# A change to a kernel

A Trainium2 kernel in raw Bass. Each change is traced through the code before it is run; then its result is given, and at the end why.

## The kernel

This version passes the check below. Parts that the changes do not touch are left out, as marked.

~~~python
import numpy as np
import concourse.bass as bass
from concourse import mybir
from contextlib import ExitStack
F32 = mybir.dt.float32
F32R = mybir.dt.float32r
BF16 = mybir.dt.bfloat16
F16 = mybir.dt.float16
I32 = mybir.dt.int32
ALU = mybir.AluOpType
ACT = mybir.ActivationFunctionType
AX = mybir.AxisListType
P = 128
# ... lines 14 to 16 left out
DH = P // H
HG = 4
# ... lines 19 to 23 left out
BLK = 256
# ... lines 25 to 46 left out
GT = 4
# ... lines 48 to 104 left out
NSTILL = max(b for b, (kind, _) in enumerate(ORDER) if kind == "s") + 1
# ... lines 106 to 132 left out
def spread_constants():
    c = np.zeros((P, D_N), np.float32)
    k, f = np.arange(P), np.arange(P)
    for t in range(GT):
# ... lines 137 to 139 left out
                if h // HG == b // 3:
                    at = (t * 6 + b) * 32 + t * HG + h % HG
                    c[r, [at, at + 16]] = 1.0
        src = 32 * (f // 32) + HG * t + f % 32 // DH
        c[:, D_X + t * P:D_X + (t + 1) * P] = k[:, None] == src[None, :]
    return c
def after(eng, sem, count):
    if isinstance(count, int) and count <= 0:
        return
    eng.wait_ge(sem, count)
def live(n):
    return 0 <= n < NGRP
W_K0 = 4
W_Q0 = W_K0 + P
W_HEAD = W_Q0 + P
W_V0 = W_HEAD
W_O0 = W_V0 + P
W_R0 = W_O0 + P
W_Q1 = W_R0 + E
W_K1 = W_Q1 + P
W_V1 = W_K1 + P
W_P1 = W_V1 + P
W_R1 = W_P1 + P
W_N = W_R1 + E
def build(nc, a, out):
    ctx = ExitStack()
    with ctx:
        sems = {}
        def S(name):
            if name not in sems:
                sems[name] = ctx.enter_context(nc.semaphore(name))
            return sems[name]
        def sb(name, shape, dt=F32):
            return ctx.enter_context(nc.sbuf_tensor(name, shape, dt))
        x_sb = sb("x_sb", [P, NT, P])
        xa = sb("xa", [P, NT, TOPK, ROW])
        ids = sb("ids", [P, NPAIR], I32)
        w_all = sb("w_all", [P, NWB * WMAX])
        w_blk = [w_all[:, i * WMAX:(i + 1) * WMAX] for i in range(NWB)]
        w_sh = sb("w_sh", [P, WSC])
        sb2 = sb("sb2", [P, 1])
        cst = sb("cst", [P, K_N])
        wa = sb("wa", [P, W_N])
        wq0, wk0, wv0, wo0 = (wa[:, i:i + P] for i in (W_Q0, W_K0, W_V0, W_O0))
        wq1, wk1, wv1, wp1 = (wa[:, i:i + P] for i in (W_Q1, W_K1, W_V1, W_P1))
        wr = [wa[:, i:i + E] for i in (W_R0, W_R1)]
        qk_col = wa[:, 0:4]
        bias = sb("bias", [P, 6, P])
        rb = sb("rb", [P, E])
        tri = sb("tri", [P, P], BF16)
        pairm = sb("pairm", [P, P], BF16)
        same = sb("same", [P, P], BF16)
# ... lines 192 to 197 stand in the diff
        sm = [sb(f"sm{i}", [P, NCK * P]) for i in range(2)]
        kf4 = sb("kf4", [P, GT * NK])
        rden = sb("rden", [P, P])
        rdx = sb("rdx", [P, GT * P])
        cxm = sb("cxm", [P, 3, GT * H])
        lent = [sb(f"lent{i}", [P, 1024])[:] for i in range(2)]
        lg = sb("lg", [P, NT, E])
        lg2 = sb("lg2", [P, CT, E])
        eqs = sb("eqs", [P, CT, E])
        top = sb("top", [P, TOPK, CT])
        first = sb("first", [P, TOPK, CT])
        high_ = [sb(f"high{i}", [P, CT], I32) for i in range(2)]
        oh = sb("oh", [P, NT, TOPK, E], BF16)
        delta = [sb(f"delta{i}", [P, CT]) for i in range(2)]
        exd = [sb(f"exd{i}", [P, CT]) for i in range(2)]
        wsum = sb("wsum", [P, CT])
        gate = [xa[:, :, c, P + 1:P + 2].rearrange("p t o -> p (t o)") for c in range(TOPK)]
        csum = sb("csum", [P, NCH, P], BF16)
        cnt = sb("cnt", [1, E])
        cnt_i = sb("cnt_i", [1, E], I32)
        til_i = sb("til_i", [1, 2, E], I32)
        til = sb("til", [1, 2, E])
        upto = sb("upto", [1, 2, E, E])
        cum = sb("cum", [1, 2, E])
        excess = sb("excess", [1, 1])
        split = sb("split", [1, E])
        edge = sb("edge", [1, 2, E + 1])
        whole = sb("whole", [1, E])
        base = sb("base", [1, 2, E])
        tail_i = sb("tail_i", [1, E], I32)
        tail = sb("tail", [1, E])
        posn = sb("posn", [P, TOPK * CT, E])
        slot = sb("slot", [P, TOPK * CT])
        slot_i = sb("slot_i", [P, NPAIR], I32)
        inside = sb("inside", [1, 2, NSLOT, E])
        index = sb("index", [1, 2, NSLOT])
        spare = sb("spare", [1, 2, NSLOT])
        e_i = sb("e_i", [1, 3, 2 * NSLOT], I32)
        erow = sb("erow", [1, 3, 2 * NSLOT])
        mark = sb("mark", [1, 1])
        low_i = sb("low_i", [1, len(SETS) * NYB], I32)
        low = sb("low", [1, len(SETS) * NYB])
        pre = sb("pre", [1, len(SETS)])
        until = sb("until", [1, len(SETS)])
        below = sb("below", [1, len(SETS), NYB * NQ])
        xr = [sb(f"xr{i}", [P, 2, ROW]) for i in range(NXR)]
        xT = [sb(f"xT{i}", [P, BLK]) for i in range(2)]
        hg = [sb(f"hg{i}", [P, NC0, BLK]) for i in range(2)]
        hT = [sb(f"hT{i}", [P, NC1, BLK]) for i in range(2)]
        ysb = [sb(f"ysb{i}", [P, 2, P]) for i in range(NYB)]
        xeT_all = sb("xeT_all", [P, NT * P])
        hS = [sb(f"hS{i}", [P, GT * P]) for i in range(4)]
# ... lines 250 to 257 left out
        xn0, xnT0, oT0, xeT0 = lent[0][:, 0:512], lent[0][:, 512:1024], lent[1][:, 0:512], lent[1][:, 512:1024]
# ... lines 259 to 270 left out
        table = sb("table", [1, 1])
        pairs = [ctx.enter_context(nc.psum_tensor(f"pair{i}", [P, 1024], F32)) for i in range(4)]
        bank = [p[:, i * 512:(i + 1) * 512] for p in pairs for i in range(2)]
# ... lines 274 to 302 left out
        def _(sp):
# ... lines 304 to 400 left out
        def _(pool):
# ... lines 402 to 404 left out
            g.memset(ones_row[:], 1.0).then_inc(S("pool_const"), 1)
# ... lines 406 to 413 left out
            def link(ins):
                links[0] += 1
                ins.then_inc(S("pool_link"), 1)
                pool.wait_ge(S("pool_link"), links[0])
            def inverse_std(l, w, name, u):
                pool.wait_ge(S(f"{name}_var"), NGRP * l + u + 1)
                if name == "ln" and l == 0:
                    after(pool, S("xn_ready0"), u)
# ... lines 422 to 442 left out
            def attention0():
                def residual_bias(u):
                    pool.wait_ge(S("xn_ready0"), u + 1)
                    pool.wait_ge(S("bias0_ready"), 1)
                    xg = x_sb[:, GT * u:GT * (u + 1), :]
                    g.tensor_tensor(xg, xg, bias[:, 0, :].unsqueeze(1).to_broadcast([P, GT, P]), ALU.add)\
                        .then_inc(S("x_bias0"), 1)
                def keys(u):
                    pool.wait_ge(S("kf_ready"), u + 1)
                    after(pool, S("s_done"), 2 * GT * (u - 1))
                    for t in range(GT):
                        last = g.tensor_tensor(kblk[u % 2][t].rearrange("p (h k) -> p h k", h=HG),
                                               kf4[:, t * NK:(t + 1) * NK].unsqueeze(1).to_broadcast([P, HG, NK]),
                                               cst[:, K_H4:K_REV].unsqueeze(2).to_broadcast([P, HG, NK]), ALU.mult)
                    last.then_inc(S("kblk_ready"), 1)
                for v in range(-1, NGRP):
# ... lines 459 to 470 left out
                    if v == -1:
                        g.tensor_copy(kvm_all[:].rearrange("p (t c) -> p t c", t=NT)[:, :, P + H:KVC],
                                      cst[:, K_H16:K_H4].unsqueeze(1).to_broadcast([P, NT, H])).then_inc(S("kvm_const"), 1)
                    if live(v - 3):
                        scatter(0, v - 3, 4, 6)
                    if live(v - 2):
                        gate_exp(0, v - 2)
                    if live(v - 3):
                        scatter(0, v - 3, 6, NPS)
                    if live(v - 1):
                        inverse_std(0, 1, "lne", v - 1)
                residual_bias(U_LAST)
                scatter(0, U_LAST - 2, 0, 4)
                inverse_std(0, 1, "lne", U_LAST)
                gate_exp(0, U_LAST - 1)
                scatter(0, U_LAST - 2, 4, NPS)
                scatter(0, U_LAST - 1, 0, 2)
                gate_exp(0, U_LAST)
                scatter(0, U_LAST - 1, 2, NPS)
                scatter(0, U_LAST, 0, NPS)
            def attention1():
                for u in range(-2, NGRP + 2):
                    if live(u + 1):
                        inverse_std(1, 0, "ln", u + 1)
                    if live(u - 2):
                        scatter(1, u - 2, 3, NPS)
                    if live(u - 1):
                        gate_exp(1, u - 1)
                        scatter(1, u - 1, 0, 3)
                    if live(u):
                        inverse_std(1, 1, "lne", u)
            def results(l):
                for u in range(l * NB, (l + 1) * NB):
                    pool.wait_ge(S("y_ready"), u + 1)
                    for t in range(tiles_of(u)):
                        g.indirect_dma_start(y_dram[l], bass.IndirectOffsetOnAxis(
                            ap=xr[u % NXR][:, t, P:P + 1].bitcast(I32), axis=0), ysb[u % NYB][:, t, :], None)\
                            .then_inc(S(f"y_out{u % NYB}"), 16)
            def rows_sorted(l):
                pool.wait_ge(S("xs_padded"), 16 * (l + 1) * E)
                pool.wait_ge(S(f"rows{l}"), TOPK * 16 * NT)
                g.memset(mark[:], 0.0).then_inc(S("sorted"), 1)
            attention0()
            rows_sorted(0)
            results(0)
            attention1()
            rows_sorted(1)
            results(1)
        @block.scalar
        def _(act):
            s_ = nc.scalar
            def first_row(i, n):
                act.dma_start(bias[:, i, :], a[n].partition_broadcast(P)).then_inc(S("bias_in0"), 16)
            act.dma_start(wa[:, 0:W_HEAD], a["wa"][:, 0:W_HEAD]).then_inc(S("head_in"), 16)
            act.dma_start(cst[:], a["cst"]).then_inc(S("cst_in"), 16)
            act.dma_start(wa[:, W_HEAD:W_N], a["wa"][:, W_HEAD:W_N]).then_inc(S("wa_in"), 16)
# ... lines 527 to 533 stand in the diff
            def normed(w, t, dst, src):
                return s_.activation(dst, src, ACT.Identity, bias=nmr4[w][:, t:t + 1], scale=rstd4[w][:, t:t + 1])
            def keep_input(l, u):
                act.wait_ge(S("lne_norm"), NGRP * l + u + 1)
                for t in range(GT):
                    last = normed(1, t, xa[:, GT * u + t, :, 0:P],
                                  x_sb[:, GT * u + t, :].unsqueeze(1).to_broadcast([P, TOPK, P]))
                last.then_inc(S(f"xe_ready{l}"), 1)
            def norm_input(l, u, dst):
# ... lines 543 to 548 stand in the diff
                r = act.value_load(tail_i[0:1, k:k + 1], min_val=0, max_val=(E - 1) * PITCH + NTOK)
                act.dma_start(xs_dram[l][bass.ds(r, P), :], a["pads"][k * P:(k + 1) * P, :]).then_inc(S("xs_padded"), 16)
            def context_values(g):
                act.wait_ge(S("cx_vals"), g + 1)
                copy_out(kvm(g)[0:NK, :, 0:P], bank[2 + g % 2][0:NK, :].rearrange("k (t d) -> k t d", t=GT))\
                    .then_inc(S("cx_v"), 1)
            def context_exp(g):
                act.wait_ge(S("cx_sub"), g + 1)
                s_.activation(cxk[g][0:NK, :], cxk[g][0:NK, :], ACT.Exp).then_inc(S("cx_exp"), 1)
            def attention0():
                def exps(T, gs):
                    for gr in gs:
                        G = NG * T + gr
                        act.wait_ge(S("t_done"), G + 1)
                        after(act, S("pvd_done"), T - 1)
                        after(act, S("pvn_done"), T - 1)
                        n = unit_columns(gr)
                        s_.activation(pT[T % 2][gr][:, 0:n], bank[2 + gr % 2][:, 0:n], ACT.Exp, scale=SCALE)\
                            .then_inc(S("exp_done"), 1)
                def kept_turned(u):
                    act.wait_ge(S("xeT_done0"), u + 1)
                    copy_out(xeT0, bank[kept_bank(u)][:]).then_inc(S("xeT_ready0"), 1)
                def input_turned(u):
                    act.wait_ge(S("xnT_done0"), u + 1)
                    copy_out(xnT0, bank[7][:]).then_inc(S("xnT_ready0"), 1)
                def expanded(u):
                    act.wait_ge(S("rdx_done"), u + 1)
                    copy_out(rdx[:], bank[rdx_bank(u)][:]).then_inc(S("rdx_ready"), 1)
                def key_features(u):
                    act.wait_ge(S("k_done"), u + 1)
                    after(act, S("kblk_ready"), u)
                    s_.activation(kf4[:], bank[7][:, 0:GT * NK], ACT.Identity, bias=qk_col[:, 1:2])\
                        .then_inc(S("kf_ready"), 1)
                def values_kept(u):
                    act.wait_ge(S("v_done"), u + 1)
                    after(act, S("vm_ready"), vm_count(u - 1))
                    if u == 2:
                        act.wait_ge(S("vm_ready_a"), 16 * NVA)
                    copy_out(value_stage(u), bank[7 if u else 5][0:NK, :]).then_inc(S("v_kept"), 1)
                def queries(u):
                    act.wait_ge(S("q_done0"), u + 1)
                    after(act, S("s_done"), 2 * GT * (u - 1))
                    s_.activation(qT4[u % 2][:], bank[7][:], ACT.Identity, bias=qk_col[:, 0:1])\
                        .then_inc(S("qT_ready"), 1)
                def first_values():
                    act.wait_ge(S("v_kept"), 1)
                    blocks = w_all[:, 0:GT * VB].rearrange("p (x c) -> p x c", c=VB // 2)
                    stage = value_stage(0).rearrange("k (x c) -> k x c", c=P // 2)
                    for h, k0, k1, r0, col in value_pieces()[NVP - NVA:]:
                        act.dma_start(blocks[r0:r0 + k1 - k0, :, col:col + DH], stage[k0:k1, :, h * DH:(h + 1) * DH])\
                            .then_inc(S("vm_ready_a"), 16)
                for T in range(-GT, NT):
# ... lines 601 to 617 left out
                    if s == 1 and live(v + 1):
                        norm_input(0, v + 1, xn0)
# ... lines 620 to 639 left out
            def routed(l):
                nc_ = (NC0, NC1)[l]
                bcol = (B0, B1)[l]
                def up(u):
                    k, w, n = u % 2, w_blk[u % NWB], tiles_of(u) * P
                    for c in range(nc_):
                        src = chunk(bank[2 * k + c // 2], c % 2, BLK)[:, 0:n]
                        act.wait_ge(S("up_done"), 2 * u + c // 2 + 1)
                        if l == 0:
                            after(act, S("h_ready"), NC0 * (u - 2) + c + 1)
                            s_.activation(hg[k][:, c, 0:n], src, ACT.Silu, bias=w[:, bcol + c:bcol + c + 1])\
                                .then_inc(S("silu_done"), 1)
                        else:
                            after(act, S("down_done"), u - 1)
                            s_.activation(hT[k][:, c, 0:n], src, ACT.Gelu, bias=w[:, bcol + c:bcol + c + 1])\
# ... lines 655 to 659 left out
            def attention1():
                def gelu(u, k):
                    i = (16 * (u - 1) - 8 + k) // 2
                    if 0 <= i < NC1S * NGRP:
# ... lines 664 to 666 left out
                        s_.activation(hS[i % 4][:], bank[4 + i % 2][:], ACT.Gelu, bias=w_sh[:, col:col + 1])\
# ... lines 668 to 671 left out
                def shared_out(u):
# ... lines 673 to 676 left out
                    s_.activation(yS[u % 2][:], bank[6][:], ACT.Identity, bias=sb2[:], scale=1.0 / NSH)\
                        .then_inc(S("sy_ready"), 1)
                for u in range(-1, NGRP + 2):
# ... lines 680 to 687 left out
                    if live(u):
                        act.wait_ge(S("f_sub"), u + 1)
                        s_.activation(e4, qb4, ACT.Exp).then_inc(S("f_exp"), 1)
# ... lines 691 to 717 left out
        def _(dve):
            v = nc.vector
            links = [0]
            def link(ins):
                links[0] += 1
                ins.then_inc(S("route"), 1)
                dve.wait_ge(S("route"), links[0])
            def choose(l, c, k):
                ts = slice(c * CT, (c + 1) * CT)
                def over_e(ap):
                    return ap.unsqueeze(2).to_broadcast([P, CT, E])
                rev = cst[:, K_REV:K_LE].unsqueeze(1).to_broadcast([P, CT, E])
                if k == 0:
                    after(dve, S("delta"), NCH * l + c)
                    src = lg[:, ts, :]
                else:
                    src = lg2[:]
                    link(v.scalar_tensor_tensor(src, oh[:, ts, 0, :], -BIG, lg[:, ts, :], ALU.mult, ALU.add))
                link(v.reduce_max(top[:, k, :], src, AX.X))
                link(v.tensor_tensor(eqs[:], src, over_e(top[:, k, :]), ALU.is_equal))
# ... lines 738 to 745 left out
            def sums(l, c):
                n = NPS * E
                dve.wait_ge(S("colsum"), NCH * l + c + 1)
                v.tensor_copy(csum[0:n, c, :], rank_bank(l)[0:n, 0:1].to_broadcast([n, P])).then_inc(S("csum"), 1)
# ... lines 750 to 758 left out
            def slots(l, c):
# ... lines 760 to 766 left out
                link(v.tensor_tensor(posn[:, 0:n, :], rank_bank(l)[:, 0:n * E].rearrange("p (c e) -> p c e", e=E),
                                     cst[:, K_BASE:K_N].unsqueeze(1).to_broadcast([P, n, E]), ALU.add))
# ... lines 769 to 776 left out
            def block_list(l):
# ... lines 778 to 783 left out
                link(v.tensor_tensor(upto[:], til[:].unsqueeze(2).to_broadcast([1, 2, E, E]),
# ... lines 785 to 787 left out
                link(v.tensor_tensor(split[:], cum[:, 0, :], excess[:].to_broadcast([1, E]), ALU.min))
                link(v.tensor_tensor(edge[:, 0, 1:E + 1], cum[:, 0, :], split[:], ALU.subtract))
                link(v.tensor_tensor(edge[:, 1, 1:E + 1], cum[:, 1, :], split[:], ALU.add))
                def over_slots(ap):
                    return ap.unsqueeze(2).to_broadcast([1, 2, NSLOT, E])
                link(v.tensor_tensor(index[:], cst[0:1, K_INDEX:K_SPARE].rearrange("p (k i) -> p k i", k=2),
                                     edge[:, :, E:E + 1].to_broadcast([1, 2, NSLOT]), ALU.add))
                link(v.tensor_tensor(inside[:], over_slots(edge[:, :, 0:E]),
                                     index[:].unsqueeze(3).to_broadcast([1, 2, NSLOT, E]), ALU.is_le))
# ... lines 797 to 801 left out
                link(v.tensor_tensor(base[:], cst[0:1, K_BASE:K_N].unsqueeze(1).to_broadcast([1, 2, E]), edge[:, :, 0:E],
# ... lines 803 to 812 left out
            def low_counts(l):
                n = len(SETS)
                link(v.tensor_tensor(until[:], pre[:], edge[:, 0, E - 1:E].to_broadcast([1, n]), ALU.add))
                link(v.tensor_tensor(below[:, :, NSTILL:NB], index[:, 0, ISTILL:NBIG].unsqueeze(1)
                                     .to_broadcast([1, n, NB - NSTILL]),
                                     until[:].unsqueeze(2).to_broadcast([1, n, NB - NSTILL]), ALU.is_lt))
                link(v.reduce_sum(low[:].rearrange("p (i k) -> p i k", i=n),
                                  below[:].rearrange("p i (j k) -> p i k j", k=NYB), AX.X))
                done = cst[0:1, K_DONE + l * NYB:K_DONE + (l + 1) * NYB].unsqueeze(1).to_broadcast([1, n, NYB])
# ... lines 822 to 824 left out
            def routed(l):
# ... lines 826 to 841 left out
                def outputs(u):
# ... lines 843 to 846 left out
                    v.tensor_tensor(y, bank[4 + u % 2][:, 0:n * P].rearrange("p (t d) -> p t d", t=n),
                                    w_blk[u % NWB][:, ycol:ycol + P].unsqueeze(1).to_broadcast([P, n, P]), ALU.add)\
                        .then_inc(S("y_sum"), 1)
                    dve.wait_ge(S("y_sum"), u + 1)
                    v.tensor_tensor(y, y, xr[u % NXR][:, 0:n, P + 1:P + 2].to_broadcast([P, n, P]), ALU.mult)\
# ... lines 852 to 884 left out
            def context_shift(g):
# ... lines 886 to 889 left out
                v.tensor_tensor(heads(cxk[g][0:NK, :]), k, cxm[0:NK, 0, :].unsqueeze(2).to_broadcast([NK, GT * H, DH]),
                                ALU.subtract).then_inc(S("cx_sub"), 1)
            def context_soft(g, step):
# ... lines 893 to 899 left out
                if step == 2:
                    v.tensor_tensor(cx, cx, cxm[0:NK, 2, :].unsqueeze(2).to_broadcast([NK, GT * H, DH]), ALU.mult)\
                        .then_inc(S("cx_soft"), 1)
            def context_kept(g):
# ... lines 904 to 907 left out
                v.tensor_tensor(kv[:, :, :, 0:P], got[:, :, :, 0:P],
                                cst[:, K_BD:K_H16].unsqueeze(1).unsqueeze(1).to_broadcast([P, 2, 2, P]), ALU.mult)
                v.tensor_tensor(kv[:, :, :, P:P + H],
                                cst[:, K_H16:K_H4].unsqueeze(1).unsqueeze(1).to_broadcast([P, 2, 2, H]),
                                got[:, :, :, P:P + 1].to_broadcast([P, 2, 2, H]), ALU.mult).then_inc(S("kvm_ready"), 1)
            def attention0():
                def score(ab):
                    return pairs[0][:].rearrange("q (b c) -> q b c", b=2)[:, :, 0:HG * NK]\
                        .rearrange("q b (h k) -> q b h k", h=HG)
                def score_max(T, ab):
                    dve.wait_ge(S("s_done"), 2 * T + ab + 1)
                    link(v.reduce_max(smax[ab][:].rearrange("q (b h) -> q b h", b=2), score(ab), AX.X))
                def score_sub(T, ab):
                    after(dve, S("t_done"), NG * (T - 1) + 2 * ab + 2)
                    v.tensor_tensor(sm[ab][:, 0:SPAN].rearrange("q (b h k) -> q b h k", b=2, k=NK), score(ab),
                                    smax[ab][:].rearrange("q (b h) -> q b h", b=2).unsqueeze(3)
                                    .to_broadcast([P, 2, HG, NK]), ALU.subtract).then_inc(S("s_sub"), 1)
                def tiles(u):
                    return x_sb[:, GT * u:GT * (u + 1), :]
                def inverse_sums(u):
                    dve.wait_ge(S("pvd_done"), GT * (u + 1))
                    v.reciprocal(rden[:], bank[5][:, 0:P]).then_inc(S("rden"), 1)
                def logits(u):
                    dve.wait_ge(S("logit_done0"), u + 1)
                    v.tensor_copy(lg[:, GT * u:GT * (u + 1), :], bank[logit_bank(u)][:, 0:GT * E].rearrange("p (t e) -> p t e", e=E))\
                        .then_inc(S("lg_ready0"), 1)
                    dve.wait_ge(S("lg_ready0"), u + 1)
                def output(u):
                    dve.wait_ge(S("rdx_ready"), u + 1)
                    dve.wait_ge(S("pvn_done"), GT * (u + 1))
                    v.tensor_tensor(oT0, bank[4][:], rdx[:], ALU.mult).then_inc(S("o_ready0"), 1)
                def residual(u):
                    dve.wait_ge(S("proj_done0"), u + 1)
                    dve.wait_ge(S("x_bias0"), u + 1)
                    v.tensor_tensor(tiles(u), tiles(u), bank[proj_bank(u)][:].rearrange("p (t d) -> p t d", t=GT), ALU.add)\
                        .then_inc(S("x_added0"), 1)
                    dve.wait_ge(S("x_added0"), u + 1)
                def first_window(v_, s):
                    if s == 0 and live(v_ - 3):
                        gates(0, v_ - 3)
                    if s == 1 and live(v_ - 2):
                        logits(v_ - 2)
                    if s == 2 and live(v_ - 2):
                        choose(0, v_ - 2, 0)
                    if s == 3 and live(v_ - 1):
                        residual(v_ - 1)
                def second_window(v_, s):
                    if s == 0 and live(v_ - 3):
                        slots(0, v_ - 3)
                    if s == 0 and live(v_ - 1):
                        inverse_sums(v_ - 1)
                    if s == 1 and live(v_ - 1):
                        output(v_ - 1)
                    if s == 2 and live(v_ - 2):
                        choose(0, v_ - 2, 1)
                    if s == 3 and live(v_ - 2):
                        sums(0, v_ - 2)
                    if s == 3 and live(v_ - 1):
                        moments(0, 1, "lne", v_ - 1)
# ... lines 967 to 972 stand in the diff
                v.memset(ones_b[:], 1.0).then_inc(S("dve_const"), 1)
                link(v.memset(edge[:], 0.0))
                link(v.memset(pre[:], 0.0))
                link(v.memset(below[:], 0.0))
                v.tensor_copy(tri[:], cst[:, K_TRI:K_PAIR]).then_inc(S("dve_const"), 1)
                v.tensor_copy(pairm[:], cst[:, K_PAIR:K_SAME]).then_inc(S("dve_const"), 1)
                v.tensor_copy(same[:], cst[:, K_SAME:K_BD]).then_inc(S("dve_const"), 1)
                dve.wait_ge(S("head_in"), 16)
                v.tensor_copy(rden[:], qk_col[:, 2:3].to_broadcast([P, P])).then_inc(S("bv_wide"), 1)
                dve.wait_ge(S("kvm_const"), 1)
                for T in range(-GT, NT):
                    v_, s = divmod(T, GT)
                    if live(v_):
                        score_max(T, 0)
                        score_sub(T, 0)
                    first_window(v_, s)
                    if live(v_):
                        score_max(T, 1)
                        score_sub(T, 1)
                    second_window(v_, s)
                    if T == -2:
                        dve.wait_ge(S("bv_done"), 1)
                        dve.wait_ge(S("bias_in0"), 32)
                        v.tensor_tensor(bias[:, 0, :], bank[6][:, 0:P], bias[:, 1, :], ALU.add)\
                            .then_inc(S("bias0_ready"), 1)
                inverse_sums(U_LAST)
                gates(0, U_LAST - 2)
                slots(0, U_LAST - 2)
                output(U_LAST)
                v.tensor_copy(rden[:], qk_col[:, 3:4].to_broadcast([P, P])).then_inc(S("bv_wide"), 1)
                residual(U_LAST)
                moments(0, 1, "lne", U_LAST)
                logits(U_LAST - 1)
                choose(0, U_LAST - 1, 0)
                choose(0, U_LAST - 1, 1)
                sums(0, U_LAST - 1)
                context_shift(0)
                gates(0, U_LAST - 1)
                slots(0, U_LAST - 1)
                context_shift(1)
                logits(U_LAST)
                choose(0, U_LAST, 0)
                choose(0, U_LAST, 1)
                sums(0, U_LAST)
                context_shift(2)
                region_tails(0)
                block_list(0)
                context_shift(3)
                gates(0, U_LAST)
                slots(0, U_LAST)
                for g in range(4, NGRP):
# ... lines 1024 to 1034 left out
            def attention1():
                def over_d(ap):
                    return ap.unsqueeze(2).to_broadcast([P, GT * H, DH])
# ... lines 1038 to 1043 left out
                def with_bias(u):
                    dve.wait_ge(S("xn_ready1"), u + 1)
                    v.tensor_tensor(tiles(u), tiles(u), bias[:, 5, :].unsqueeze(1).to_broadcast([P, GT, P]), ALU.add)\
                        .then_inc(S("x_bias1"), 1)
                def query(u):
                    dve.wait_ge(S("q1_done"), u + 1)
                    link(v.tensor_tensor(qb4.rearrange("p (t d) -> p t d", t=GT),
                                         bank[1][:].rearrange("p (t d) -> p t d", t=GT),
                                         bias[:, 2, :].unsqueeze(1).to_broadcast([P, GT, P]), ALU.add))
                    link(v.reduce_max(fmax4[:], heads(qb4), AX.X))
                    v.tensor_tensor(heads(qb4), heads(qb4), over_d(fmax4[:]), ALU.subtract).then_inc(S("f_sub"), 1)
                def logits(u):
                    dve.wait_ge(S("logit_done1"), u + 1)
                    link(v.tensor_tensor(lg[:, GT * u:GT * (u + 1), :],
                                         bank[1][:, 0:GT * E].rearrange("p (t e) -> p t e", e=E),
                                         rb[:].unsqueeze(1).to_broadcast([P, GT, E]), ALU.add))
                def output(u):
                    def by_tile(ap):
                        return ap.rearrange("p (t h d) -> p t h d", t=GT, d=DH)
                    def over(a, b):
                        return frec4[:, :, a:b].unsqueeze(3).to_broadcast([P, GT, H, DH])
# ... lines 1065 to 1128 left out
        def _(pe):
            mm = nc.tensor.matmul
            def one(out_, l_, r_):
                return mm(out_, l_, r_, start=True, stop=True)
            def turn(out_, in_):
                return nc.tensor.transpose(out_, in_, ident)
            oh2 = oh[:].rearrange("p t c e -> p (t c e)")
            def column_sums(l, c):
                n = NPS * E
                pe.wait_ge(S("delta"), NCH * l + c + 1)
                after(pe, S("csum"), NCH * l + c - 1)
                one(rank_bank(l)[0:n, 0:1], oh2[:, c * n:(c + 1) * n], ones_b[:]).then_inc(S("colsum"), 1)
            def ranks(l, c):
                n = NPS * E
                pe.wait_ge(S("csum"), NCH * l + c + 1)
                after(pe, S("slots"), NCH * l + c - 1)
                o_ = rank_bank(l)[:, 0:n]
                mm(o_, tri[:], oh2[:, c * n:(c + 1) * n], start=True, stop=False)
                for k in range(c):
                    mm(o_, csum[0:n, k, :], same[0:n, 0:n], start=False, stop=False)
                mm(o_, csum[0:n, c, :], pairm[0:n, 0:n], start=False, stop=True).then_inc(S("ranks"), 1)
                if c == NCH - 1:
                    for k in range(NCH):
                        last = mm(bank[4 - l][:, 0:E], csum[0:n, k, :], same[0:n, 0:E], start=(k == 0),
                                  stop=(k == NCH - 1))
                    last.then_inc(S("counts"), 1)
            def context_values(g):
                after(pe, S("cx_v"), g - 1)
                for t in range(GT):
                    at = (GT * g + t) * NK
                    last = one(bank[2 + g % 2][0:NK, t * P:(t + 1) * P], ctx_all[:, at:at + NK], wv1)
                last.then_inc(S("cx_vals"), 1)
            def context_keys(g):
                after(pe, S("cx_sub"), g - 1)
                mm(bank[g % 2][0:NK, :], ones_row[:, 0:NK], bias[0:1, 3, :].unsqueeze(1).to_broadcast([1, GT, P]),
                   start=True, stop=False)
                for t in range(GT):
                    at = (GT * g + t) * NK
                    last = mm(bank[g % 2][0:NK, t * P:(t + 1) * P], ctx_all[:, at:at + NK], wk1,
                              start=False, stop=(t == GT - 1))
                last.then_inc(S("cx_keys"), 1)
            def keep_clock(n, b):
                for _ in range(n):
                    one(bank[b][:], ident, cst[:, 0:512])
            def context_product(g):
                pe.wait_ge(S("cx_soft"), g + 1)
                after(pe, S("kvm_ready"), g - 1)
                for t in range(GT):
                    at = t // 2 * 512 + t % 2 * (P + 1)
                    last = one(pairs[2 + g % 2][:, at:at + P + 1], cxk[g][0:NK, t * P:(t + 1) * P],
                               kvm(g)[0:NK, t, 0:P + 1])
                last.then_inc(S("kvp_done"), 1)
# ... lines 1181 to 1190 stand in the diff
                        pe.wait_ge(S("qT_ready"), u + 1)
                        pe.wait_ge(S("kblk_ready"), u + 1)
                    after(pe, S("s_sub"), 2 * T + ab)
                    for i in range(2):
                        r = slice(32 * (2 * ab + i), 32 * (2 * ab + i) + 32)
                        last = one(bank[i][:, 0:HG * NK], tile(qT4[u % 2], t)[r, :], kblk[u % 2][t][r, :])
                    last.then_inc(S("s_done"), 1)
                def turns(T, gs):
                    for gr in gs:
                        G = NG * T + gr
                        pe.wait_ge(S("s_sub"), 2 * T + gr // 2 + 1)
                        after(pe, S("exp_done"), G - 1)
                        for i in range(unit_columns(gr) // P):
                            last = turn(tile(bank[2 + gr % 2], i), tile(sm[gr // 2], 3 * (gr % 2) + i))
                        last.then_inc(S("t_done"), 1)
                def weights_of(T, gr, i):
                    c = chunk_of(3 * (gr % 2) + i)
                    return tile(pT[T % 2][gr // 2 * 2 + c // 3], c % 3)
                def weighted(T):
                    u, t = divmod(T, GT)
                    pe.wait_ge(S("exp_done"), NG * (T + 1))
                    if t == 0:
                        pe.wait_ge(S("vm_ready"), vm_count(u + 1))
                        if u == 0:
                            pe.wait_ge(S("vm_ready_a"), 16 * NVA)
                        after(pe, S("o_ready0"), u)
                    for i in range(3):
                        for gr in range(NG):
                            r = slice(32 * gr, 32 * gr + 32)
                            at = (gr * 3 + i) * 32
                            last = mm(tile(bank[4], t)[r, :], vm(u, t)[:, at:at + 32], weights_of(T, gr, i),
                                      start=(i == 0), stop=(i == 2))
                    last.then_inc(S("pvn_done"), 1)
                def summed(T):
                    u, t = divmod(T, GT)
                    if T == 0:
                        pe.wait_ge(S("dcst_in"), 16)
                    if t == 0:
                        after(pe, S("rden"), u)
                    pe.wait_ge(S("exp_done"), NG * (T + 1))
                    for i in range(3):
                        for gr in range(NG):
                            r = slice(32 * gr, 32 * gr + 32)
                            at = (t * 6 + gr % 2 * 3 + i) * 32
                            last = mm(bank[5][r, 0:P], dcst[:, at:at + 32], weights_of(T, gr, i),
                                      start=(t == 0 and i == 0), stop=(t == GT - 1 and i == 2))
                    last.then_inc(S("pvd_done"), 1)
                def logits(u):
                    pe.wait_ge(S("xeT_ready0"), u + 1)
                    for t in range(GT):
                        last = one(bank[logit_bank(u)][:, t * E:(t + 1) * E], tile(xeT0, t), wr[0])
                    last.then_inc(S("logit_done0"), 1)
                def expand(u):
                    pe.wait_ge(S("rden"), u + 1)
                    if u != U_LAST:
                        after(pe, S("lg_ready0"), u)
                    for t in range(GT):
                        last = one(tile(bank[rdx_bank(u)], t), dcst[:, D_X + t * P:D_X + (t + 1) * P], rden[:])
                    last.then_inc(S("rdx_done"), 1)
                def kept_turned(u):
                    pe.wait_ge(S("xe_ready0"), u + 1)
                    if u != U_LAST:
                        after(pe, S("slots"), u)
                    for t in range(GT):
                        last = turn(tile(bank[kept_bank(u)], t), xa[:, GT * u + t, 0, 0:P])
                    last.then_inc(S("xeT_done0"), 1)
                def keys(u):
                    after(pe, S("qT_ready"), u)
                    if u == 0:
                        pe.wait_ge(S("head_in"), 16)
                    pe.wait_ge(S(f"ctx_in{min(u, NEARLY)}"), 16)
                    one(bank[7][:, 0:GT * NK], wk0, ctx_all[:, u * GT * NK:(u + 1) * GT * NK])\
                        .then_inc(S("k_done"), 1)
                def values(u):
                    pe.wait_ge(S("kf_ready"), u + 1)
                    if u == 0:
                        pe.wait_ge(S("wa_in"), 16)
                    for t in range(GT):
                        at = (GT * u + t) * NK
# ... lines 1270 to 1281 stand in the diff
                def project(u):
                    pe.wait_ge(S("o_ready0"), u + 1)
# ... lines 1284 to 1297 stand in the diff
                        input_turned(v + 1)
                    if s == 3 and live(v - 2):
                        after(pe, S("x_added0"), v)
                        column_sums(0, v - 2)
                    if T > 0 and s > 1:
                        weighted(T - 1)
                    if T > 0 and s == 0:
                        summed(T - 1)
                    if 0 <= T + 1 < NT:
# ... lines 1307 to 1312 stand in the diff
                        summed(T - 1)
                    if s == 0 and live(v - 2):
                        kept_turned(v - 2)
                    if s == 0 and live(v + 1):
                        keys(v + 1)
                    if s == 1 and live(v + 1):
# ... lines 1319 to 1332 stand in the diff
                pe.wait_ge(S("s_sub"), 2 * NT)
                pe.wait_ge(S("bias_in0"), 32)
                context_keys(0)
                kept_turned(U_LAST - 1)
                project(U_LAST)
                logits(U_LAST - 1)
                context_keys(1)
                context_values(0)
                context_values(1)
                column_sums(0, U_LAST - 1)
                ranks(0, U_LAST - 1)
                kept_turned(U_LAST)
                context_values(2)
                logits(U_LAST)
                context_keys(2)
                context_values(3)
                pe.wait_ge(S("slots"), U_LAST)
                column_sums(0, U_LAST)
                ranks(0, U_LAST)
                pe.wait_ge(S("bv_wide"), 2)
                one(bank[5][:, 0:P], rden[:], wp1).then_inc(S("bv_done"), 1)
                for g in range(3, NGRP):
                    context_keys(g)
                    if live(g + 1):
                        context_values(g + 1)
            def routed(l):
                nc_ = (NC0, NC1)[l]
                nu = UP // P
                u0, u1 = l * NB, (l + 1) * NB
                def h_count(u):
                    return NC0 * NB * l + nc_ * (u - u0)
                def turn_x(u):
                    pe.wait_ge(S(f"xr_in{u % NXR}"), 16 * (u // NXR + 1))
                    after(pe, S("xT_ready"), u)
                    for t in range(tiles_of(u)):
                        last = turn(bank[6][:, t * P:(t + 1) * P], xr[u % NXR][:, t, 0:P])
                    last.then_inc(S("xT_done"), 1)
                def up(u):
                    k, w, n = u % 2, w_blk[u % NWB], tiles_of(u) * P
                    pe.wait_ge(S("xT_ready"), u + 1)
                    pe.wait_ge(S(f"w_in{u % NWB}"), 16 * (u // NWB + 1))
                    after(pe, S("h_ready"), h_count(max(u - 1, u0)))
                    for c in range(nu):
                        last = one(chunk(bank[2 * k + c // 2], c % 2, BLK)[:, 0:n], chunk(w, c, P), xT[k][:, 0:n])
                        if c % 2 == 1:
                            last.then_inc(S("up_done"), 1)
                def down(u):
                    k, w = u % 2, w_blk[u % NWB]
                    after(pe, S("y_sum"), u - 1)
                    pe.wait_ge(S("h_ready"), h_count(u + 1))
                    for t in range(tiles_of(u)):
                        for c in range(nc_):
# ... lines 1385 to 1406 left out
            def attention1():
                def tile(ap, t):
                    return ap[:, t * P:(t + 1) * P]
# ... lines 1410 to 1415 left out
                def shared_up(i):
# ... lines 1417 to 1420 left out
                    one(bank[4 + i % 2][:], w_sh[:, s * B1 + c * P:s * B1 + (c + 1) * P],
# ... lines 1422 to 1431 left out
                def shared_turn(u):
# ... lines 1433 to 1435 left out
                    for t in range(GT):
                        last = turn(tile(bank[7], t), tile(yS[u % 2], t))
                    last.then_inc(S("sT_done"), 1)
                def turns(src, name):
                    for t in range(GT):
                        last = turn(tile(bank[0], t), src(t))
# ... lines 1442 to 1446 left out
                def query(u):
                    pe.wait_ge(S("xnT_ready1"), u + 1)
                    after(pe, S("x_added1"), u)
                    for t in range(GT):
                        last = one(tile(bank[1], t), tile(xnT4, t), wq1)
# ... lines 1452 to 1459 left out
                def logits(u):
                    pe.wait_ge(S("xeT_ready1"), u + 1)
                    for t in range(GT):
                        last = one(bank[1][:, t * E:(t + 1) * E], tile(xeT_all, GT * u + t), wr[1])
                    last.then_inc(S("logit_done1"), 1)
                def values(u):
# ... lines 1466 to 1468 left out
                    for t in range(GT):
                        last = one(nums[:, t, 0:KVC], tile(eT4, t), kvm_all[:, (GT * u + t) * KVC:(GT * u + t + 1) * KVC])
# ... lines 1471 to 1474 left out
                def project(u):
                    pe.wait_ge(S("oT_ready1"), u + 1)
                    for t in range(GT):
                        last = one(tile(bank[1], t), tile(oT4, t), wp1)
# ... lines 1479 to 1564 left out
~~~

## The check

Each version is built for the chip and then run in the instruction-level simulator with its race detector on. The run must end, and the outputs must be finite and agree with the reference within bounds. A version can fail by a data race, a semaphore race, a deadlock, NaN or inf, wrong values, a read of memory that it has not written, or a refusal by the build. The simulator fills memory that was never written with NaN and refuses most reads of bytes that still belong to an earlier tile.

## Change 1, to the kernel above

~~~diff
--- before.py
+++ after.py
@@ -192,6 +192,7 @@
         ones_b = sb("ones_b", [P, 1], BF16)
         ones_row = sb("ones_row", [1, P])
         ident = cst[:, K_ID:K_TRI]
+        warm = sb("warm", [P, P])
         kvm_all = sb("kvm_all", [P, NT * KVC])
         wide = [sb(f"wide{g}", [P, 512]) for g in range(NG)]
         smax = [sb(f"smax{i}", [P, 2 * HG]) for i in range(2)]
@@ -527,7 +528,7 @@
             first_row(1, "bo0")
             first_row(3, "bk1")
             act.wait_ge(S("pool_const"), 8)
-            s_.activation(table[:], ones_row[:, 0:1], ACT.Exp).then_inc(S("table"), 1)
+            s_.activation(table[:], ones_row[:, 0:1], ACT.Exp)
             act.wait_ge(S("head_in"), 16)
             def copy_out(dst, src):
                 return s_.activation(dst, src, ACT.Copy)
@@ -543,6 +544,8 @@
                 act.wait_ge(S("ln_norm"), NGRP * l + u + 1)
                 for t in range(GT):
                     last = normed(0, t, dst[:, t * P:(t + 1) * P], x_sb[:, GT * u + t, :])
+                    if l == 0 and u == 0 and t < GT - 1:
+                        last.then_inc(S("xn_tile"), 1)
                 last.then_inc(S(f"xn_ready{l}"), 1)
             def tail_rows(l, k):
                 act.wait_ge(S("tails"), l + 1)
@@ -967,6 +970,7 @@
                     if s == (3 if v_ < 0 else 1) and live(v_ + 2):
                         dve.wait_ge(S(f"x_in{min(v_ + 2, NEARLY)}"), 16)
                         moments(0, 0, "ln", v_ + 2)
+                link(v.memset(warm[:], 0.0))
                 dve.wait_ge(S("x_in0"), 16)
                 moments(0, 0, "ln", 0)
                 dve.wait_ge(S("cst_in"), 16)
@@ -1181,10 +1185,9 @@
             def attention0():
                 def tile(ap, t):
                     return ap[:, t * P:(t + 1) * P]
-                def turns4(b, src, name):
-                    for t in range(GT):
-                        last = turn(tile(bank[b], t), tile(src, t))
-                    last.then_inc(S(name), 1)
+                def busy(n, reps, b=3):
+                    for _ in range(n):
+                        one(bank[b][:, 0:reps * P], warm[:], warm[:].unsqueeze(1).to_broadcast([P, reps, P]))
                 def score(T, ab):
                     u, t = divmod(T, GT)
                     if t == 0 and ab == 0:
@@ -1270,12 +1273,17 @@
                         last = one(tile(bank[7 if u else 5], t)[0:NK, :], ctx_all[:, at:at + NK], wv0)
                     last.then_inc(S("v_done"), 1)
                 def input_turned(u):
-                    pe.wait_ge(S("xn_ready0"), u + 1)
                     if u == 0:
                         pe.wait_ge(S("cst_in"), 16)
                     else:
                         pe.wait_ge(S("v_kept"), u + 1)
-                    turns4(7, xn0, "xnT_done0")
+                    for t in range(GT):
+                        if u == 0 and t < GT - 1:
+                            pe.wait_ge(S("xn_tile"), t + 1)
+                        else:
+                            pe.wait_ge(S("xn_ready0"), u + 1)
+                        last = turn(tile(bank[7], t), tile(xn0, t))
+                    last.then_inc(S("xnT_done0"), 1)
                 def query(u):
                     pe.wait_ge(S("xnT_ready0"), u + 1)
                     one(bank[7][:], wq0, xnT0).then_inc(S("q_done0"), 1)
@@ -1284,14 +1292,20 @@
                     for t in range(GT):
                         last = one(tile(bank[proj_bank(u)], t), tile(oT0, t), wo0)
                     last.then_inc(S("proj_done0"), 1)
+                pe.wait_ge(S("route"), 1)
+                busy(3, 4)
                 for T in range(-GT, NT):
                     v, s = divmod(T, GT)
+                    if T == -3:
+                        busy(1, 2)
                     if live(v):
                         score(T, 1)
                     if s == 1 and live(v - 2):
                         logits(v - 2)
                     if live(v):
                         turns(T, (0, 1))
+                    if T in (0, 1):
+                        busy(1, 4, 6)
                     if s == 1 and live(v - 1):
                         expand(v - 1)
                     if s == 2 and live(v + 1):
@@ -1307,6 +1321,8 @@
                         score(T + 1, 0)
                     if live(v):
                         turns(T, (2, 3))
+                    if T in (0, 1):
+                        busy(1, 4, 6)
                     if T > 0 and s <= 1:
                         weighted(T - 1)
                     if T > 0 and s > 0:
@@ -1319,14 +1335,19 @@
                         values(v + 1)
                     if s == 2 and live(v - 1):
                         project(v - 1)
+                    if T == -2:
+                        busy(1, 2)
                     if s == 2 and live(v + 1):
                         query(v + 1)
+                    if T == -2:
+                        busy(1, 2)
                     if s == 3 and live(v - 2):
                         ranks(0, v - 2)
                     if T == -3:
                         pe.wait_ge(S("bv_wide"), 1)
                         one(bank[6][:, 0:P], rden[:], wo0).then_inc(S("bv_done"), 1)
                         pe.wait_ge(S("dve_const"), 4)
+                        busy(1, 2)
                 summed(NT - 1)
                 weighted(NT - 1)
                 expand(U_LAST)
~~~

### Trace

1. Hunks in order.
- New SBUF tensor `warm`, [128,128] F32, 512 bytes per partition.
- The ACT `table` activation loses its increment of `S("table")`.
- `norm_input` gains increments of `xn_tile` for l=0, u=0, t=0..2.
- DVE `attention0` starts with `link(v.memset(warm[:], 0.0))`, which raises `route`.
- PE: `turns4` goes and `busy` comes, a matmul of `warm` by `warm` into bank 3 or 6.
- PE `input_turned` waits per tile on `xn_tile`, then on `xn_ready0`.
- PE: a wait `route >= 1` and `busy(3, 4)` ahead of the loop.
- PE: `busy(1, 2)` on bank 3, once before the scores at T=-3 and once at its end, and twice at T=-2; `busy(1, 4, 6)` on bank 6 twice each at T=0 and T=1.

2. Space and counts. `warm` adds 512 bytes per partition. The total cannot be formed, since several dimensions are left out. The semaphore names change one for one: `table` leaves and `xn_tile` arrives, so the number of semaphores does not rise.

3. Does anything wait on `S("table")`? No printed line does. The `table` tensor is written by this one activation and no printed line reads it. Its input `ones_row` is covered by `act.wait_ge(S("pool_const"), 8)`. ACT lines around 691 to 717 are left out; no verdict is drawn from them.

4. Who writes `warm` before PE reads it? In the DVE code `links = [0]`, and the memset is the first statement of the body of `attention0`, following only nested function definitions. Its `link` makes links[0]=1, increments `route` at completion, and DVE waits for 1. PE runs `pe.wait_ge(S("route"), 1)` before `busy(3, 4)`. No printed `link` executes earlier, so value 1 can only come from the memset. Later DVE links raise `route` in order, and a greater-or-equal wait stays met. There is no clear of `route` in the printed lines. All 128x128 elements are written, so no NaN is read.

5. Could the new wait deadlock? The DVE memset stands before `dve.wait_ge(S("x_in0"), 16)` and depends on nothing on PE. Closed.

6. Is the operand form legal? `busy(3,4)`: output `bank[3][:, 0:512]`, 2048 bytes, one bank; stationary [128,128]; moving [128,4,128] with a zero step, 512 columns. For reps=2 the output is 256 columns and the moving operand 2x128. The same pairing of a flat output with a broadcast 3-D moving operand stands in `context_keys`: `bias[0:1, 3, :].unsqueeze(1).to_broadcast([1, GT, P])` into `bank[g % 2][0:NK, :]`. Both operands are F32 in SBUF with K=128. The 512-column limit of the moving operand and the one-bank limit of the output, which the Trainium skill's TensorE page gives, both hold.

7. Bank 3 before T=0. Its other user in the T loop of `attention0` is `turns`, `bank[2 + gr % 2]` for gr=1 and 3, only when `live(v)`, thus T>=0. `exps` reads it after `t_done`. The busy writes at T=-4 entry, T=-3 and T=-2 are all issued earlier on PE. Matmuls complete in program order, so the transposes of T=0 overwrite the zeros. The first `t_done` increment follows those busy writes. No other engine touches bank 3 in the prologue: `keys` and `input_turned` use 7, `values(0)` uses 5, and `bv_done` uses 6.

8. Bank 6 at T=0. PE wrote `bank[6][:, 0:P]` at T=-3 for `bv_done`, and DVE reads it at T=-2: `v.tensor_tensor(bias[:, 0, :], bank[6][:, 0:P], ...)`, incrementing `bias0_ready`. PE has no wait on `bias0_ready` near `busy(1, 4, 6)`. Can the busy matmul overwrite or collide with that read?
At T=0 PE first runs `score(0, 1)`, which has `after(pe, S("s_sub"), 2 * T + ab)` = 1, and `turns(0, (0, 1))` waits `s_sub >= 1`. The first `s_sub` increment belongs to DVE `score_sub(0, 0)`, issued in the T=0 trip, after the T=-2 bias add. The VectorE queue is strict FIFO, and a held-over pipeline is excluded further: `score_max(0, 0)` sits between with a completed `link`. So the read has ended before `s_sub` is 1, and the busy write follows. Closed by `pe.wait_ge(S("s_sub"), 2 * T + gr // 2 + 1)`.

9. Does a live result sit in bank 6 at T=0 or 1, whatever the unseen bank helpers return? `expand(v-1)` starts at T=5, `project(v-1)` at T=6, `kept_turned(v-2)` at T=8, `logits(v-2)` at T=9, and `column_sums(0, v-2)` at T=11. `input_turned(1)` at T=2 uses 7. `summed(0)` and `weighted(0)` use 5 and 4. So bank 6 holds nothing awaited during T=0 and T=1. Later users start with `start=True` or a transpose, so set `has_written` bits do no harm.

10. `input_turned(0)` by tile. ACT: t=0,1,2 increment `xn_tile` to 1,2,3, and t=3 is `last` and increments `xn_ready0` to 1. PE waits 1, 2, 3, then `xn_ready0 >= 1`. Tile t of `xn0` is complete when count t+1 arrives. No instruction carries two increments, and for u>=1 no `xn_tile` increment is made.
For u=1: `v_kept >= 2`, then `xn_ready0 >= 2` before t=0, the old condition. For the last u the same holds.

11. Bank 7 at u=0, now written earlier. `keys(0)` wrote it and ACT `key_features(0)` read it. `values(0)`, issued at s==1, waits `kf_ready >= 1`, so that read is over before `input_turned(0)` at s==2. While PE turns tile 0, ACT still writes tiles 1 to 3 of `xn0`, which are disjoint columns in SBUF; ACT reads bank 7 next only after `xnT_done0`. `ident` is covered by `cst_in`.

12. Removed `turns4`: its only printed caller was `input_turned`; the increment of `xnT_done0` is kept once per u. `busy` uses default b=3 and clashes with no name.

13. Weighing. No fault was found. The riskiest access is the bank 6 busy write at T=0 against DVE's bias add, closed by the `s_sub` wait ahead of it. What remains is the unseen SBUF total and any unseen wait on `table`. The forecast is a pass.

Verdict before the run: it passes the check (chance of passing: 88 in 100).

### Result

The version passed the check. It also gave the right result on a Trainium2 chip.

## Why change 1 passed

A near version failed with a data race:

~~~text
PsumBankConflict: PSUM bank conflict (core 0): Activation READ(pair1) and the earlier PE WRITE(pair1) both use PSUM bank 3, partitions 0-31, and nothing orders them: the earlier instruction is PE instruction #28 and engine Activation is only synchronized with PE instructions through #27.
Prior Instruction I-9519 :  PE Matmult out=[dt.float32@pair1_set+512:[[1024, 128], [1, 512]]] in=[dt.float32@warm_set:[[128, 128], [0, 4], [1, 128]], dt.float32@warm_set:[[128, 128], [1, 128]]] start_tensor_calc=True stop_tensor_calc=True tile_size=(128, 128) tile_position=(0, 0) 
[cut]
~~~

From that version to this one:

~~~diff
--- before.py
+++ after.py
@@ -1186,7 +1186,7 @@
                 def tile(ap, t):
                     return ap[:, t * P:(t + 1) * P]
-                def busy(n, reps):
+                def busy(n, reps, b=3):
                     for _ in range(n):
-                        one(bank[3][:, 0:reps * P], warm[:], warm[:].unsqueeze(1).to_broadcast([P, reps, P]))
+                        one(bank[b][:, 0:reps * P], warm[:], warm[:].unsqueeze(1).to_broadcast([P, reps, P]))
                 def score(T, ab):
                     u, t = divmod(T, GT)
@@ -1306,5 +1306,5 @@
                         turns(T, (0, 1))
                     if T in (0, 1):
-                        busy(1, 4)
+                        busy(1, 4, 6)
                     if s == 1 and live(v - 1):
                         expand(v - 1)
@@ -1323,5 +1323,5 @@
                         turns(T, (2, 3))
                     if T in (0, 1):
-                        busy(1, 4)
+                        busy(1, 4, 6)
                     if T > 0 and s <= 1:
                         weighted(T - 1)
~~~

The place most easily broken is the bank that the filler matmuls write once the loop is live. In the near version `busy(1, 4)` wrote `bank[3]` straight after `turns(T, (0, 1))`. The gr=1 transposes had just filled `bank[2 + gr % 2]`, bank 3, and raised `t_done`. ACT's `exps` waits only on `t_done` before reading that bank, so the next PE write is unordered with the read. The message agrees: Activation is synchronized through #27, and #28 is a 512-column matmul of `warm` into `pair1_set+512`, bank 3. It is likely the first `busy` at T=0, after the gr=1 turns.

Here the call is `busy(1, 4, 6)`. During T=0 and T=1 no other engine reads bank 6. The last reader is DVE's bias add at T=-2. PE passes `pe.wait_ge(S("s_sub"), 2 * T + gr // 2 + 1)` in `turns` first, and the first `s_sub` increment comes from `score_sub(0, 0)`, later on DVE behind a completed `link`. The `busy` fillers on bank 3 that remain are all issued before T=0, ahead of the first transposes into bank 3 and of any `t_done`; the PSUM page gives program order for matmuls. The deciding rule is also that page's: two engines on one bank and quadrant need ordering. The message applies it.

The trace in hindsight. The forecast was right. Step 8 decided it, with step 7 for the earlier bank 3 fillers and step 9 for the absence of a pending result in bank 6. Step 7 names `exps` as reading bank 3 after `t_done`, the very read that the near version hit, though the trace does not say why the T=0 and T=1 fillers had to leave bank 3. Steps 2 and 3 left doubts on unprinted lines, the SBUF total and an unseen wait on `table`; the pass settles both. The broadcast operand's legality in step 6 is confirmed by the build and the chip run.

To carry over. When filler matmuls are added between a producer's semaphore increment and another engine's read, check that their PSUM bank is not the one just handed over, and name the wait that puts the last reader of the chosen bank before them.
